# A change to a kernel

A Trainium2 kernel in Tile for eight cores. Each change is traced through the code before it is run; then its result is given, and at the end why.

## The inputs

From the reference program:

~~~python
kernel_name = 'mk_seq_postln_d1_jaxref_r2_9bd3cb'
~~~

The reference program's inputs, by name, type and shape, before any split over the cores:

~~~text
L0_attn_x: bfloat16 [4, 2048, 512]
L0_attn_band_importance: bfloat16 [1, 1024]
L0_attn_Wq: bfloat16 [512, 512]
L0_attn_bq: bfloat16 [512]
L0_attn_Wk: bfloat16 [512, 512]
L0_attn_bk: bfloat16 [512]
L0_attn_Wv: bfloat16 [512, 512]
L0_attn_bv: bfloat16 [512]
L0_attn_Wo: bfloat16 [512, 512]
L0_attn_bo: bfloat16 [512]
L0_attn_gamma: bfloat16 [512]
L0_attn_beta: bfloat16 [512]
L0_ffn_weight: bfloat16 [512, 512]
~~~

## The kernel

This version passes the check below.

~~~python
import numpy as np
from contextlib import ExitStack
from concourse import mybir
import concourse.bass as bass
BF = mybir.dt.bfloat16
F16 = mybir.dt.float16
I32 = mybir.dt.int32
F32 = mybir.dt.float32
ACT = mybir.ActivationFunctionType
OP = mybir.AluOpType
AX = mybir.AxisListType
ET = mybir.EngineType
D = 512
L = 2048
LB = 1024
HG = 4
KT = 16
QBS = [(0, 256), (256, 256), (512, 256), (768, 128), (896, 128)]
SCALE = 1.0 / float(np.sqrt(32.0))
EPS = 1e-5
RND = 192.0
RS = 1.0 / float(np.sqrt(512.0))
def input_shard_spec():
    return {"L0_attn_x": (("core_a", "core_b"), None, None)}
def _hadamard():
    h = np.array([[1.0]])
    while h.shape[0] < D:
        h = np.block([[h, h], [h, -h]])
    return h
class Jobs:
    STEP = 1810
    def __init__(self):
        self.items = []
        self.now = 0
        self.cur = 0
        self.done = set()
        self.dve = 0
        self.bank = 0
        self.spent = 0
        self.acc = 0
    def add(self, name, gen, lane=None, cost=1050, after=0):
        self.items.append([name, gen, after, lane, cost])
    def _step(self, item):
        try:
            pe, evac, rest, item[4] = next(item[1])
        except StopIteration:
            self.done.add(item[0]); print("JOB", item[0], self.now/1000)
            self.items.remove(item)
            return
        self.spent += pe
        self.cur += pe
        self.dve = max(self.dve, self.cur + 100) + evac
        if pe:
            self.bank = self.dve + 150
        self.dve += rest
        item[2] = self.dve + 150
    def begin(self, taken):
        self.now += self.STEP
        self.cur = self.now + taken
    def fill(self, limit, wait, cap):
        end = self.now + limit
        while True:
            lanes, pick, at = set(), None, end
            for it in self.items:
                if it[3] is not None and it[3] in lanes:
                    continue
                lanes.add(it[3])
                if not it[4]:
                    if it[2] <= end and self.dve - self.cur <= cap:
                        pick, at = it, self.cur
                        break
                    continue
                t = max(self.cur, it[2], self.bank)
                if t + it[4] <= end and t < at and t <= self.cur + wait and self.dve - t - it[4] <= cap + 300:
                    pick, at = it, t
            if pick is None:
                break
            self.cur = at
            self._step(pick)
    def need(self, name):
        while name not in self.done:
            self._step(next(it for it in self.items if it[0] == name))
    def flush(self):
        while self.items:
            self._step(self.items[0])
def kernel(tc, ins, outs):
    nc = tc.nc
    x = ins["L0_attn_x"]
    out = outs[0][:, :, :].flatten_outer_dims().rearrange("(r i p) d -> i p r d", r=8, p=128)
    ident_d = nc.inline_tensor(np.eye(128).astype(mybir.dt.np(BF)), name="ident_c")
    had_d = nc.inline_tensor(_hadamard().astype(mybir.dt.np(F16)), name="hada_c")
    with ExitStack() as st:
        E = st.enter_context
        cst = E(tc.sbuf_pool(name="cst", bufs=1))
        pp = E(tc.sbuf_pool(name="pp", bufs=12))
        wk = E(tc.sbuf_pool(name="wk", bufs=1))
        sm = E(tc.sbuf_pool(name="sm", bufs=4))
        gt = E(tc.sbuf_pool(name="gt", bufs=2))
        S_ps = E(tc.psum_pool(name="S_ps", bufs=3))
        A_ps = E(tc.psum_pool(name="A_ps", bufs=1))
        X_ps = E(tc.psum_pool(name="X_ps", bufs=1))
        E(tc.manual_schedule(engines={ET.PE, ET.Activation, ET.DVE, ET.Pool, ET.SP}))
        V, A, G, T = nc.vector, nc.scalar, nc.gpsimd, nc.tensor
        ident = cst.tile([128, 128], BF, name="ident")
        xr = cst.tile([128, 8, D], BF, name="xr")
        wf = cst.tile([128, 4, D], BF, name="wf")
        mwork = gt.tile([128, 8, D], BF, name="every")
        bcol = cst.tile([128, 3, 4], BF, name="bcol")
        wT = {n: cst.tile([128, 4, D], BF, name="wT_" + n) for n in "kqvof"}
        xT = cst.tile([128, 4, L], BF, name="xT")
        wkey = {"k": "L0_attn_Wk", "q": "L0_attn_Wq", "v": "L0_attn_Wv", "o": "L0_attn_Wo"}
        half = nc.sync.partition_id() % 2
        start = [half * 1024, 1024 - half * 1024]
        def load_wT(n, a, b):
            nc.sync.dma_start_transpose(out=wT[n][:, :, a:b], in_=ins[wkey[n]][a:b, :])
        def load_xT(a, b):
            o, r = a // 1024, a % 1024
            nc.sync.dma_start_transpose(out=xT[:, :, a:b], in_=x[0, bass.ds(start[o] + r, b - a), :])
        nc.scalar.dma_start(out=ident[:], in_=ident_d[:, :])
        wkq = gt.tile([128, 8, D], BF, name="every")
        for i, n in enumerate("kqv"):
            nc.scalar.dma_start(out=wkq[:, i, :], in_=ins[wkey[n]][0:128, :])
        work = mwork[0:1, 0:3, :].rearrange("p a d -> p (a d)")
        nc.gpsimd.dma_start(out=work[:, 0:LB], in_=ins["L0_attn_band_importance"][:, :])
        for i, nm in enumerate(("L0_attn_bk", "L0_attn_bq", "L0_attn_bv")):
            nc.gpsimd.dma_start(out=bcol[:, i, :], in_=ins[nm][:].rearrange("(c p) -> p c", p=128))
        ident16 = cst.tile([128, 128], F16, name="ident16")
        load_xT(0, 256)
        load_xT(256, 512)
        load_xT(512, 1024)
        load_xT(1024, 1536)
        load_xT(1536, 2048)
        for n in "kqv":
            load_wT(n, 128, 512)
        load_wT("o", 0, 512)
        nc.sync.dma_start(out=wf[:], in_=ins["L0_ffn_weight"][:, :].rearrange("(c p) d -> p c d", p=128))
        nc.sync.dma_start(out=xr[:], in_=x[0, bass.ds(start[0], 1024), :].rearrange("(t p) d -> p t d", p=128))
        hada_t = cst.tile([128, 4, D], F16, name="hada_t")
        nc.sync.dma_start(out=hada_t[:], in_=had_d[:, :].rearrange("(c p) d -> p c d", p=128))
        bc = cst.tile([128, 3, D], BF, name="bc")
        gamma, beta, bo_b = bc[:, 0, :], bc[:, 1, :], bc[:, 2, :]
        for i, nm in enumerate(("L0_attn_gamma", "L0_attn_beta", "L0_attn_bo")):
            nc.sync.dma_start(out=bc[:, i, :], in_=ins[nm][:].rearrange("(a d) -> a d", a=1).broadcast_to([128, D]))
        kT = cst.tile([128, HG, L], BF, name="kT")
        qT = cst.tile([128, HG, 1024], BF, name="qT")
        v = cst.tile([128, KT, 16, 33], BF, name="v")
        mcol = cst.tile([128, KT], F32, name="mcol")
        one = cst.tile([1, 1], BF, name="one")
        G.memset(one[:], 1.0)
        G.tensor_copy(ident16[:], ident[:])
        bqk = cst.tile([128, 2, 4], F32, name="bqk")
        wide = [False]
        def side(dt):
            if wide[0]:
                t = S_ps.tile([128, 1024], F32, name="S")
                f = t[:, 0:512]
            else:
                t = X_ps.tile([128, 512], F32, name="side")
                f = t[:, :]
            return f if dt == F32 else f.bitcast(dt)
        def f_tr(oc):
            def g():
                ps = side(BF)
                for c in range(4):
                    T.transpose(ps[:, c * 128:(c + 1) * 128], wf[:, oc, c * 128:(c + 1) * 128], ident[:])
                V.tensor_copy(wT["f"][:, :, oc * 128:(oc + 1) * 128], ps[:, 0:512].rearrange("p (c k) -> p c k", c=4))
                yield 280, 330, 0, 0
            return g()
        def proj_job(n, hg, a, b, act=False):
            dst, bi = (kT, 0) if n == "k" else (qT, 1)
            def g():
                ps = side(F32)[:, 0:b - a]
                for c in range(4):
                    T.matmul(ps, lhsT=wT[n][:, c, hg * 128:(hg + 1) * 128], rhs=xT[:, c, a:b], start=c == 0, stop=c == 3)
                if act:
                    A.activation(dst[:, hg, a:b], ps, ACT.Identity, bias=bqk[:, bi, hg:hg + 1])
                else:
                    V.tensor_scalar(dst[:, hg, a:b], ps, bqk[:, bi, hg:hg + 1], None, op0=OP.add)
                yield 2 * (b - a), 600, 0, 0
            return g()
        def v_job(hg, k4):
            def g():
                ps = side(F32)
                for i in range(4):
                    kt = k4 * 4 + i
                    for c in range(4):
                        T.matmul(ps[:, i * 128:(i + 1) * 128], lhsT=xT[:, c, kt * 128:(kt + 1) * 128], rhs=wT["v"][:, c, hg * 128:(hg + 1) * 128], start=c == 0, stop=c == 3)
                V.tensor_tensor(v[:, k4 * 4:(k4 + 1) * 4, hg * 4:(hg + 1) * 4, 0:32], ps.rearrange("p (i h d) -> p i h d", i=4, h=4),
                                mcol[:, k4 * 4:(k4 + 1) * 4].unsqueeze(2).unsqueeze(3).broadcast_to([128, 4, 4, 32]), op=OP.mult)
                yield 1100, 600, 0, 0
            return g()
        keep = mwork[0:1, 5:7, :].rearrange("p a d -> p (a d)")
        def mask_top():
            top = cst.tile([1, 8], BF, name="top8")
            G.memset(work[:, LB:LB + 8], 3.0e38)
            V.max(out=top[:], in_=work[:, 0:LB])
            V.memset(top[:, 3:8], 3.0e38)
            V.match_replace(out=work[:, 0:LB + 8], in_to_replace=top[:], in_values=work[:, 0:LB + 8], imm_value=-3.3e38)
            V.tensor_scalar(keep, work[:, 0:LB], -3.2e38, None, op0=OP.is_gt)
        def mask_job():
            ps = side(F32)
            for kt in range(8):
                T.matmul(ps[:, kt:kt + 1], lhsT=keep[:, kt * 128:(kt + 1) * 128], rhs=one[:], start=True, stop=True)
            mnat = cst.tile([128, 24], F32, name="mnat")
            V.memset(mnat[:], 1.0)
            V.tensor_copy(mnat[:, 0:8], ps[:, 0:8])
            V.tensor_copy(mnat[:, 16:24], ps[:, 0:8])
            hv = V.partition_id() % 2
            V.tensor_copy(mcol[:], mnat[:, bass.ds(hv * 8, 16)])
            G.tensor_copy(v[:, :, :, 32], mcol[:].unsqueeze(2).broadcast_to([128, KT, 16]))
            yield 560, 600, 300, 0
        J = Jobs()
        wide[0] = True
        junk = cst.tile([128, 512], BF, name="junk")
        V.memset(junk[:], 0.0)
        jexp = sm.tile([128, 1], F32, name="jexp")
        A.activation(jexp[:], junk[:, 0:1], ACT.Exp)
        acc = [A_ps.tile([128, 512], F32, name="acc")]
        def warm(n):
            for _ in range(n):
                T.matmul(acc[0][:, 264:512], lhsT=ident[:], rhs=junk[:, 0:248], start=True, stop=True, skip_group_check=True)
        def w_first(i, n):
            ps = side(BF)
            for c in range(4):
                T.transpose(ps[:, c * 128:(c + 1) * 128], wkq[:, i, c * 128:(c + 1) * 128], ident[:])
            A.copy(wT[n][:, :, 0:128], ps[:, 0:512].rearrange("p (c k) -> p c k", c=4))
        for _ in range(5):
            T.matmul(acc[0][:], lhsT=junk[:, 0:128], rhs=junk[:], start=True, stop=True)
        w_first(0, "k")
        w_first(1, "q")
        warm(4)
        G.tensor_copy(bqk[:], bcol[:, 0:2, :])
        mask_top()
        for g in (proj_job("k", 0, 0, 256, True), proj_job("q", 0, 0, 256, True)):
            for _ in g:
                pass
        w_first(2, "v")
        warm(2)
        J.add("k0a", proj_job("k", 0, 256, 512))
        J.done.add("k00")
        J.add("mask", mask_job())
        J.add("v00", v_job(0, 0))
        J.add("k01", proj_job("k", 0, 512, 1024))
        J.add("v01", v_job(0, 1))
        J.add("k02", proj_job("k", 0, 1024, 1536))
        J.add("v02", v_job(0, 2))
        J.add("k03", proj_job("k", 0, 1536, 2048))
        J.add("v03", v_job(0, 3))
        J.add("q0b", proj_job("q", 0, 256, 512))
        J.add("q0c", proj_job("q", 0, 512, 1024))
        cb = cst.tile([128, D], F32, name="cb")
        def o_job():
            bvr = wk.tile([128, 4, 128], BF, name="bvr", tag="tr0")
            G.tensor_copy(bvr[:], bcol[:, 2, :].unsqueeze(2).broadcast_to([128, 4, 128]))
            ps = side(F32)
            for c in range(4):
                T.matmul(ps, lhsT=bvr[:, c, :], rhs=wT["o"][:, c, :], start=c == 0, stop=c == 3)
            V.tensor_tensor(cb[:], ps, bo_b, op=OP.add)
            yield 1050, 600, 0, 0
        def f_job():
            for oc in range(4):
                wq = wf
                s = sm.tile([128, 4], F32, name="fs")
                V.tensor_reduce(s[:, 0:1], wq[:, oc, :], axis=AX.X, op=OP.add, apply_absolute_value=True)
                V.tensor_scalar(s[:, 1:2], s[:, 0:1], 1.0 / D, 1e-5, op0=OP.mult, op1=OP.max)
                V.tensor_scalar(s[:, 2:3], s[:, 1:2], 0.5, None, op0=OP.mult)
                V.tensor_scalar(s[:, 3:4], s[:, 1:2], -0.5, None, op0=OP.mult)
                a = wk.tile([128, D], BF, name="qq0")
                b = wk.tile([128, D], BF, name="qq1")
                V.tensor_scalar(a[:], wq[:, oc, :], s[:, 2:3], s[:, 1:2], op0=OP.is_gt, op1=OP.mult)
                V.tensor_scalar(b[:], wq[:, oc, :], s[:, 3:4], s[:, 1:2], op0=OP.is_lt, op1=OP.mult)
                V.tensor_tensor(wq[:, oc, :], a[:], b[:], op=OP.subtract)
                yield 0, 0, 2400, 280
                yield from f_tr(oc)
        for hg in range(1, 4):
            J.add("k%d0" % hg, proj_job("k", hg, 0, 512))
            J.add("q%da" % hg, proj_job("q", hg, 0, 512))
            J.add("v%d0" % hg, v_job(hg, 0))
            for i in range(1, 4):
                J.add("k%d%d" % (hg, i), proj_job("k", hg, i * 512, (i + 1) * 512))
                J.add("v%d%d" % (hg, i), v_job(hg, i))
            J.add("q%dc" % hg, proj_job("q", hg, 512, 1024))
            if hg == 2:
                J.add("o", o_job())
                J.add("f", f_job(), cost=0, after=45000)
        ctx = {}
        tail = [False]
        def rstd(mv, n):
            r = sm.tile([128, 4, 2], F32, name="rstd")
            var = mv[:, 0:n, 1]
            V.tensor_scalar(r[:, 0, 0:n], var, EPS, None, op0=OP.add)
            V.tensor_scalar(r[:, 1, 0:n], var, EPS, -0.5, op0=OP.add, op1=OP.mult)
            V.tensor_scalar(r[:, 2, 0:n].bitcast(I32), r[:, 0, 0:n].bitcast(I32), -0.5, float(0x5F3759DF), op0=OP.mult, op1=OP.add)
            for _ in range(2):
                V.tensor_tensor(r[:, 3, 0:n], r[:, 2, 0:n], r[:, 2, 0:n], op=OP.mult)
                V.tensor_tensor(r[:, 3, 0:n], r[:, 3, 0:n], r[:, 1, 0:n], op=OP.mult)
                V.scalar_tensor_tensor(r[:, 2, 0:n], r[:, 3, 0:n], 1.5, r[:, 2, 0:n], op0=OP.add, op1=OP.mult)
            return [r[:, 2, k:k + 1] for k in range(n)]
        def stats(src, mv):
            s6 = sm.tile([128, 6], F32, name="s6")
            V.bn_stats(out=s6[:], in_=src)
            V.bn_aggr(out=mv, in_=s6[:])
        def post_job(t0, n, cx):
            def w(shape, dt, nm, tag=None):
                tag = tag or nm
                return [wk.tile(shape, dt, name=nm + str((t0 + k) % 4), tag=tag + str((t0 + k) % 4)) for k in range(n)]
            def moments(nm):
                return sm.tile([128, 2, 2], F32, name=nm)
            K = range(n)
            xa = w([128, D], F32, "xa")
            y, z = w([128, D], F32, "y"), w([128, D], F32, "z")
            for k in K:
                G.tensor_tensor(xa[k][:], xr[:, t0 + k, :], cb[:], op=OP.add)
            mv1, mv2, mv3 = moments("mv1"), moments("mv2"), moments("mv3")
            cT = w([128, 4, 128], BF, "cT", "tr")
            for k in K:
                ps = side(BF)
                for c in range(4):
                    T.transpose(ps[:, c * 128:(c + 1) * 128], cx[:, k, c * 128:(c + 1) * 128], ident[:])
                V.tensor_copy(cT[k][:], ps[:, 0:512].rearrange("p (c k) -> p c k", c=4))
                yield 280, 330, 0, 280 if k < n - 1 else 1050
            for k in K:
                ps = side(F32)
                for c in range(4):
                    T.matmul(ps, lhsT=cT[k][:, c, :], rhs=wT["o"][:, c, :], start=c == 0, stop=c == 3)
                V.tensor_tensor(y[k][:], ps, xa[k][:], op=OP.add)
                G.tensor_tensor(xa[k][:], xr[:, t0 + k, :], beta, op=OP.add)
                stats(y[k][:], mv1[:, k, :])
                yield 1050, 600, 750, 1050 if k < n - 1 else 0
            r1 = rstd(mv1, n)
            yield 0, 0, 1300, 0
            for k in K:
                V.scalar_tensor_tensor(y[k][:], y[k][:], mv1[:, k, 0:1], gamma, op0=OP.subtract, op1=OP.mult)
                V.scalar_tensor_tensor(z[k][:], y[k][:], r1[k], xa[k][:], op0=OP.mult, op1=OP.add)
                stats(z[k][:], mv2[:, k, :])
                yield 0, 0, 2100, 0
            r2 = rstd(mv2, n)
            x1 = w([128, D], F16, "x1")
            for k in K:
                V.tensor_scalar(x1[k][:], z[k][:], mv2[:, k, 0:1], r2[k], op0=OP.subtract, op1=OP.mult)
            yield 0, 0, 1300 + 470 * n, 280
            zT = w([128, 4, 128], F16, "zT", "tr")
            for k in K:
                ps = side(F16)
                for c in range(4):
                    T.transpose(ps[:, c * 128:(c + 1) * 128], x1[k][:, c * 128:(c + 1) * 128], ident16[:])
                V.tensor_copy(zT[k][:], ps[:, 0:512].rearrange("p (c k) -> p c k", c=4))
                yield 280, 330, 0, 280 if k < n - 1 else 1050
            f = [sm.tile([128, 4], F32, name="f4") for _ in K]
            qq = w([128, D], BF, "qq")
            for k in K:
                ps = side(F32)
                for c in range(4):
                    T.matmul(ps, lhsT=zT[k][:, c, :], rhs=hada_t[:, c, :], start=c == 0, stop=c == 3)
                V.tensor_reduce(f[k][:, 0:1], ps, axis=AX.X, op=OP.max, apply_absolute_value=True)
                V.tensor_scalar(f[k][:, 1:2], f[k][:, 0:1], RS, 1e-5, op0=OP.mult, op1=OP.max)
                V.reciprocal(f[k][:, 2:3], f[k][:, 1:2])
                V.tensor_scalar(f[k][:, 2:3], f[k][:, 2:3], 7.0 * RS, None, op0=OP.mult)
                V.tensor_scalar(qq[k][:], ps, f[k][:, 2:3], RND, op0=OP.mult, op1=OP.add)
                V.tensor_scalar(f[k][:, 3:4], f[k][:, 1:2], 1.0 / 7.0, None, op0=OP.mult)
                yield 1050, 1900, 70, 1050 if k < n - 1 else 280
            qTt = w([128, 4, 128], BF, "qTt", "tr")
            for k in K:
                ps = side(BF)
                for c in range(4):
                    T.transpose(ps[:, c * 128:(c + 1) * 128], qq[k][:, c * 128:(c + 1) * 128], ident[:])
                V.tensor_scalar(qTt[k][:], ps[:, 0:512].rearrange("p (c k) -> p c k", c=4), RND, 7.0, op0=OP.subtract, op1=OP.min)
                yield 280, 450, 0, 280 if k < n - 1 else 1050
            for k in K:
                ps = side(F32)
                for c in range(4):
                    T.matmul(ps, lhsT=qTt[k][:, c, :], rhs=wT["f"][:, c, :], start=c == 0, stop=c == 3)
                V.scalar_tensor_tensor(y[k][:], ps, f[k][:, 3:4], x1[k][:], op0=OP.mult, op1=OP.add)
                stats(y[k][:], mv3[:, k, :])
                yield 1050, 600, 750, 1050 if k < n - 1 else 0
            r3 = rstd(mv3, n)
            o = w([128, D], BF, "o", "qq")
            for k in K:
                (V if tail[0] else G).tensor_scalar(o[k][:], y[k][:], mv3[:, k, 0:1], r3[k], op0=OP.subtract, op1=OP.mult)
            yield 0, 0, 1300, 0
            for k in K:
                every = gt.tile([128, 8, D], BF, name="every")
                with tc.collective(replica_groups=[list(range(8))], shared_outs=[every[:]], sems=1) as cc:
                    (recv,) = cc.sems
                    cc.remote_dma_broadcast_einops(every[:], o[k][:], remote_sem=recv, repeat="R p f -> S p R f")
                    cc.wait_inc(recv, 16, acquire=[every[:]])
                nc.sync.dma_start(out=out[t0 + k], in_=every[:])
            yield 0, 0, 0, 0
        order = [(0, 0), (0, 1), (0, 2), (1, 0), (1, 1), (2, 0), (3, 0), (2, 1), (3, 1), (1, 2), (2, 2), (3, 2)] + [(hg, qb) for qb in (3, 4) for hg in range(4)]
        steps = []
        for hg, qb in order:
            nk = 512 // QBS[qb][1]
            for k0 in range(0, KT, nk):
                steps.append((hg, qb, k0, nk))
        P = {}
        def qk(s):
            hg, qb, k0, nk = steps[s]
            q0, qn = QBS[qb]
            if hg == 0 and qb == 0 and k0 < 4:
                if k0 == 2:
                    J.need("k0a")
            else:
                J.need("k%d%d" % (hg, (k0 + nk - 1) // 4))
            if (hg, qb) != (0, 0):
                J.need("q%d%s" % (hg, ("b" if hg == 0 else "a") if q0 + qn <= 512 else "c"))
            Sx = [S_ps.tile([128, 1024], F32, name="S") for _ in range(2)]
            for k in range(nk):
                kt = k0 + k
                for h in range(4):
                    T.matmul(Sx[h // 2][:, (h % 2) * 512 + k * qn:(h % 2) * 512 + (k + 1) * qn], lhsT=kT[32 * h:32 * h + 32, hg, kt * 128:(kt + 1) * 128],
                             rhs=qT[32 * h:32 * h + 32, hg, q0:q0 + qn], start=True, stop=True, tile_position=(32 * h, 0))
            for hh in range(2):
                p = pp.tile([128, 1024], BF, name="p")
                A.activation(p[:], Sx[hh][:], ACT.Exp, scale=SCALE)
                P[s, hh] = p
        def av(s):
            hg, qb, k0, nk = steps[s]
            q0, qn = QBS[qb]
            if k0 == 0 and s:
                acc[0] = A_ps.tile([128, 512], F32, name="acc")
            nq = qn // 128
            a = acc[0][:, 0:nq * 132].rearrange("p (t h d) -> p t h d", t=nq, h=4)
            J.need("v%d%d" % (hg, k0 // 4))
            for k in range(nk):
                kt = k0 + k
                for h in range(4):
                    for t in range(nq):
                        o = (h % 2) * 512 + k * qn + t * 128
                        T.matmul(a[:, t, h, :], lhsT=P[s, h // 2][:, o:o + 128], rhs=v[:, kt, hg * 4 + h, :],
                                 start=kt == 0 and t == 0 and h == 0, stop=kt == KT - 1, skip_group_check=True)
            if k0 + nk == KT:
                if hg == 0:
                    ctx[qb] = wk.tile([128, nq, D], BF, name="ctx%d" % qb)
                rc = sm.tile([128, 2, 4], F32, name="rc")
                V.reciprocal(rc[:, 0:nq, :], a[:, :, :, 32])
                V.tensor_tensor(ctx[qb][:, :, hg * 128:(hg + 1) * 128].rearrange("p t (h d) -> p t h d", h=4), a[:, :, :, 0:32],
                                rc[:, 0:nq, :].unsqueeze(3).broadcast_to([128, nq, 4, 32]), op=OP.mult)
                if hg == 3:
                    J.need("o")
                    J.need("f")
                    J.add("post%d" % (q0 // 128), post_job(q0 // 128, nq, ctx[qb]), lane="post%d" % (q0 // 256 % 2), cost=280)
        def ends(s):
            return steps[s][2] + steps[s][3] == KT
        def warm_keep(s):
            J.spent -= 350
            if steps[s][2] + steps[s][3] < KT:
                while J.spent < -300 and J.cur < J.now + 1500:
                    T.matmul(acc[0][:, 264:512], lhsT=ident[:], rhs=junk[:, 0:248], start=False, stop=True, skip_group_check=True)
                    J.spent += 130
                    J.cur += 130
            J.spent = max(min(J.spent, 400), -400)
        N = len(steps)
        nav = 0
        first = {0: ("k0a", "mask"), 1: ("v00", "k01"), 2: ("v01",), 3: ("k02",), 4: ("v02",), 5: ("k03",), 6: ("v03",)}
        qk(0)
        for n in first.pop(0):
            J.need(n)
        for s in range(N):
            if s == 6:
                wide[0] = False
            if s + 1 < N:
                qk(s + 1)
            for n in first.pop(s + 1, ()):
                J.need(n)
            J.begin(500)
            k = 0
            if s < 8:
                while nav + 6 - s // 3 <= s + 1 and k < 2:
                    av(nav)
                    nav += 1
                    k += 1
                J.bank = J.dve = J.cur
                J.fill(2000, 2000, 1200)
            else:
                behind = nav < s - 2
                cap = 250 if any(ends(a) for a in range(nav, min(nav + 3, N))) else 1200
                J.fill(2020 - (410 if behind else 0), 250, cap)
                while nav < s and (J.cur + 410 <= J.now + 1950 or nav < s - 2):
                    if steps[nav][2] == 0 and J.cur < J.acc and nav >= s - 2:
                        break
                    av(nav)
                    nav += 1
                    J.cur += 410
                    if ends(nav - 1):
                        J.dve = J.acc = max(J.dve, J.cur) + 600
                J.fill(2020, 2000, cap)
                warm_keep(nav - 1)
        while nav < N:
            av(nav)
            nav += 1
        wide[0] = True
        tail[0] = True
        J.flush()
~~~

## The check

Each version is built for the chip and then run in the instruction-level simulator with its race detector on. The run must end, and the outputs must be finite and agree with the reference within bounds. A version can fail by a data race, a semaphore race, a deadlock, NaN or inf, wrong values, a read of memory that it has not written, or a refusal by the build. The simulator fills memory that was never written with NaN and refuses most reads of bytes that still belong to an earlier tile. Tile gives a tile its slot at its first write; tiles of one tag take their slots in the order in which the code first writes them, while other ready work may be reordered; a deadlock over slots is found when the kernel is built.

## Change 1, to the kernel above

~~~diff
--- before.py
+++ after.py
@@ -18,6 +18,7 @@
 QBS = [(0, 256), (256, 256), (512, 256), (768, 128), (896, 128)]
 SCALE = 1.0 / float(np.sqrt(32.0))
 EPS = 1e-5
+SAFE = 60.0
 RND = 192.0
 RS = 1.0 / float(np.sqrt(512.0))
 def input_shard_spec():
@@ -42,7 +43,7 @@
         self.items.append([name, gen, after, lane, cost])
     def _step(self, item):
         try:
-            pe, evac, rest, item[4] = next(item[1])
+            pe, evac, rest, item[4], *later = next(item[1])
         except StopIteration:
             self.done.add(item[0]); print("JOB", item[0], self.now/1000)
             self.items.remove(item)
@@ -53,7 +54,7 @@
         if pe:
             self.bank = self.dve + 150
         self.dve += rest
-        item[2] = self.dve + 150
+        item[2] = self.dve + 150 + sum(later)
     def begin(self, taken):
         self.now += self.STEP
         self.cur = self.now + taken
@@ -99,7 +100,8 @@
         S_ps = E(tc.psum_pool(name="S_ps", bufs=3))
         A_ps = E(tc.psum_pool(name="A_ps", bufs=1))
         X_ps = E(tc.psum_pool(name="X_ps", bufs=1))
-        E(tc.manual_schedule(engines={ET.PE, ET.Activation, ET.DVE, ET.Pool, ET.SP}))
+        manual = tc.manual_schedule(engines={ET.PE, ET.Activation, ET.DVE, ET.Pool, ET.SP})
+        manual.__enter__()
         V, A, G, T = nc.vector, nc.scalar, nc.gpsimd, nc.tensor
         ident = cst.tile([128, 128], BF, name="ident")
         xr = cst.tile([128, 8, D], BF, name="xr")
@@ -209,6 +211,50 @@
             V.tensor_copy(mcol[:], mnat[:, bass.ds(hv * 8, 16)])
             G.tensor_copy(v[:, :, :, 32], mcol[:].unsqueeze(2).broadcast_to([128, KT, 16]))
             yield 560, 600, 300, 0
+        top2 = cst.tile([128, 2, 4], F32, name="top2")
+        ones4 = cst.tile([128, 4], BF, name="ones4")
+        G.memset(ones4[:], 0.0)
+        for h in range(4):
+            G.memset(ones4[32 * h:32 * h + 32, h:h + 1], 1.0)
+        def bound_job(hg):
+            for nm in ["k%d%d" % (hg, i) for i in range(4)] + ["q%da" % hg if hg else "q0b", "q%dc" % hg]:
+                J.need(nm)
+            sq = [wk.tile([128, 1024], BF, name="sq%d" % i, tag="xa%d" % i) for i in range(3)]
+            for i in range(3):
+                src = qT[:, hg, :] if i == 2 else kT[:, hg, i * 1024:(i + 1) * 1024]
+                G.tensor_tensor(sq[i][:], src, src, op=OP.mult)
+            yield 0, 0, 0, 700, 9000
+            ps = side(F32)
+            for i in range(24):
+                T.matmul(ps[:, i * 4:(i + 1) * 4], lhsT=sq[i // 8][:, (i % 8) * 128:(i % 8 + 1) * 128], rhs=ones4[:], start=True, stop=True)
+            V.tensor_reduce(top2[:, 0, hg:hg + 1], ps[:, 0:64], axis=AX.X, op=OP.max)
+            V.tensor_reduce(top2[:, 1, hg:hg + 1], ps[:, 64:96], axis=AX.X, op=OP.max)
+            yield 700, 500, 0, 0
+        flag = cst.tile([1, 1], I32, name="flag")
+        def flag_job():
+            for hg in range(4):
+                J.need("b%d" % hg)
+            mine = cst.tile([128, 2], F32, name="mine")
+            V.tensor_reduce(mine[:], top2[:], axis=AX.X, op=OP.max)
+            every = cst.tile([128, 8, 2], F32, name="tops")
+            with tc.collective(replica_groups=[list(range(8))], shared_outs=[every[:]], sems=1) as cc:
+                (recv,) = cc.sems
+                cc.remote_dma_broadcast_einops(every[:], mine[:], remote_sem=recv, repeat="R p f -> S p R f")
+                cc.wait_inc(recv, 16, acquire=[every[:]])
+            yield 0, 0, 200, 0, 15000
+            m2 = cst.tile([128, 2], BF, name="m2")
+            with nc.allow_low_precision("a bound with a wide margin"):
+                V.tensor_reduce(m2[:], every[:].rearrange("p r f -> p f r"), axis=AX.X, op=OP.max)
+            yield 0, 0, 200, 200
+            ps = side(F32)
+            for i in range(2):
+                T.matmul(ps[0:1, i * 128:(i + 1) * 128], lhsT=m2[:, i:i + 1], rhs=ident[:], start=True, stop=True)
+            t2 = cst.tile([1, 4], F32, name="t2")
+            V.tensor_reduce(t2[:, 0:2], ps[0:1, 0:256].rearrange("p (i k) -> p i k", i=2), axis=AX.X, op=OP.max)
+            V.tensor_tensor(t2[:, 2:3], t2[:, 0:1], t2[:, 1:2], op=OP.mult)
+            V.tensor_scalar(t2[:, 3:4], t2[:, 2:3], (SAFE / SCALE) ** 2, None, op0=OP.is_le)
+            V.tensor_scalar(flag[:], t2[:, 3:4], -1.0, 1.0, op0=OP.mult, op1=OP.add)
+            yield 200, 400, 500, 0
         J = Jobs()
         wide[0] = True
         junk = cst.tile([128, 512], BF, name="junk")
@@ -248,6 +294,7 @@
         J.add("v03", v_job(0, 3))
         J.add("q0b", proj_job("q", 0, 256, 512))
         J.add("q0c", proj_job("q", 0, 512, 1024))
+        J.add("b0", bound_job(0), cost=0)
         cb = cst.tile([128, D], F32, name="cb")
         def o_job():
             bvr = wk.tile([128, 4, 128], BF, name="bvr", tag="tr0")
@@ -280,6 +327,7 @@
                 J.add("k%d%d" % (hg, i), proj_job("k", hg, i * 512, (i + 1) * 512))
                 J.add("v%d%d" % (hg, i), v_job(hg, i))
             J.add("q%dc" % hg, proj_job("q", hg, 512, 1024))
+            J.add("b%d" % hg, bound_job(hg), cost=0)
             if hg == 2:
                 J.add("o", o_job())
                 J.add("f", f_job(), cost=0, after=45000)
@@ -300,7 +348,14 @@
             s6 = sm.tile([128, 6], F32, name="s6")
             V.bn_stats(out=s6[:], in_=src)
             V.bn_aggr(out=mv, in_=s6[:])
-        def post_job(t0, n, cx):
+        def send(t, o):
+            every = gt.tile([128, 8, D], BF, name="every")
+            with tc.collective(replica_groups=[list(range(8))], shared_outs=[every[:]], sems=1) as cc:
+                (recv,) = cc.sems
+                cc.remote_dma_broadcast_einops(every[:], o, remote_sem=recv, repeat="R p f -> S p R f")
+                cc.wait_inc(recv, 16, acquire=[every[:]])
+            nc.sync.dma_start(out=out[t], in_=every[:])
+        def post_job(t0, n, cx, xrow, emit):
             def w(shape, dt, nm, tag=None):
                 tag = tag or nm
                 return [wk.tile(shape, dt, name=nm + str((t0 + k) % 4), tag=tag + str((t0 + k) % 4)) for k in range(n)]
@@ -310,7 +365,7 @@
             xa = w([128, D], F32, "xa")
             y, z = w([128, D], F32, "y"), w([128, D], F32, "z")
             for k in K:
-                G.tensor_tensor(xa[k][:], xr[:, t0 + k, :], cb[:], op=OP.add)
+                G.tensor_tensor(xa[k][:], xrow(k), cb[:], op=OP.add)
             mv1, mv2, mv3 = moments("mv1"), moments("mv2"), moments("mv3")
             cT = w([128, 4, 128], BF, "cT", "tr")
             for k in K:
@@ -324,7 +379,7 @@
                 for c in range(4):
                     T.matmul(ps, lhsT=cT[k][:, c, :], rhs=wT["o"][:, c, :], start=c == 0, stop=c == 3)
                 V.tensor_tensor(y[k][:], ps, xa[k][:], op=OP.add)
-                G.tensor_tensor(xa[k][:], xr[:, t0 + k, :], beta, op=OP.add)
+                G.tensor_tensor(xa[k][:], xrow(k), beta, op=OP.add)
                 stats(y[k][:], mv1[:, k, :])
                 yield 1050, 600, 750, 1050 if k < n - 1 else 0
             r1 = rstd(mv1, n)
@@ -379,13 +434,9 @@
                 (V if tail[0] else G).tensor_scalar(o[k][:], y[k][:], mv3[:, k, 0:1], r3[k], op0=OP.subtract, op1=OP.mult)
             yield 0, 0, 1300, 0
             for k in K:
-                every = gt.tile([128, 8, D], BF, name="every")
-                with tc.collective(replica_groups=[list(range(8))], shared_outs=[every[:]], sems=1) as cc:
-                    (recv,) = cc.sems
-                    cc.remote_dma_broadcast_einops(every[:], o[k][:], remote_sem=recv, repeat="R p f -> S p R f")
-                    cc.wait_inc(recv, 16, acquire=[every[:]])
-                nc.sync.dma_start(out=out[t0 + k], in_=every[:])
+                emit(k, o[k][:])
             yield 0, 0, 0, 0
+        J.add("flag", flag_job(), cost=0, after=105000)
         order = [(0, 0), (0, 1), (0, 2), (1, 0), (1, 1), (2, 0), (3, 0), (2, 1), (3, 1), (1, 2), (2, 2), (3, 2)] + [(hg, qb) for qb in (3, 4) for hg in range(4)]
         steps = []
         for hg, qb in order:
@@ -438,7 +489,7 @@
                 if hg == 3:
                     J.need("o")
                     J.need("f")
-                    J.add("post%d" % (q0 // 128), post_job(q0 // 128, nq, ctx[qb]), lane="post%d" % (q0 // 256 % 2), cost=280)
+                    J.add("post%d" % (q0 // 128), post_job(q0 // 128, nq, ctx[qb], lambda k: xr[:, q0 // 128 + k, :], lambda k, o: send(q0 // 128 + k, o)), lane="post%d" % (q0 // 256 % 2), cost=280)
         def ends(s):
             return steps[s][2] + steps[s][3] == KT
         def warm_keep(s):
@@ -488,6 +539,60 @@
         while nav < N:
             av(nav)
             nav += 1
+        J.need("flag")
+        unsafe = nc.values_load(flag[0:1, 0:1], min_val=0, max_val=1)
         wide[0] = True
         tail[0] = True
         J.flush()
+        manual.__exit__(None, None, None)
+        wide[0] = False
+        with tc.If(unsafe > 0):
+            again = xT[:, 0:2, :].rearrange("p c (a d) -> p (c a) d", d=D)
+            mrow = xT[0:1, 2, :]
+            mcb = sm.tile([128, KT], BF, name="mcb")
+            V.tensor_copy(mcb[:], mcol[:])
+            for i in range(4):
+                ps = side(F32)
+                for k in range(4):
+                    T.matmul(ps[0:1, k * 128:(k + 1) * 128], lhsT=mcb[:, i * 4 + k:i * 4 + k + 1], rhs=ident[:], start=True, stop=True)
+                V.tensor_scalar(mrow[:, i * 512:(i + 1) * 512], ps[0:1, :], 1.0, 3.0e38, op0=OP.subtract, op1=OP.mult)
+            onerow = junk[0:1, 0:128]
+            V.memset(onerow, 1.0)
+            with tc.For_i(0, 8, 1) as t:
+                cxf = wk.tile([128, 1, D], BF, name="cxf", tag="ctx3")
+                qs = wk.tile([128, HG, 128], BF, name="qs", tag="ctx4")
+                V.tensor_copy(qs[:], qT[:, :, bass.ds(t * 128, 128)])
+                for hd in range(16):
+                    hg, h = hd // 4, hd % 4
+                    S = [S_ps.tile([128, 1024], F32, name="S") for _ in range(2)]
+                    m = sm.tile([128, 4], F32, name="rowmax")
+                    for i in range(2):
+                        for u in range(2):
+                            o = S[i][:, u * 512:(u + 1) * 512]
+                            a = i * 1024 + u * 512
+                            T.matmul(o, lhsT=onerow, rhs=mrow[:, a:a + 512], start=True, stop=False)
+                            T.matmul(o, lhsT=qs[32 * h:32 * h + 32, hg, :], rhs=kT[32 * h:32 * h + 32, hg, a:a + 512], start=False, stop=True, tile_position=(32 * h, 0))
+                        V.tensor_reduce(m[:, i:i + 1], S[i][:], axis=AX.X, op=OP.max)
+                    V.tensor_tensor(m[:, 2:3], m[:, 0:1], m[:, 1:2], op=OP.max)
+                    V.tensor_scalar(m[:, 3:4], m[:, 2:3], -SCALE, None, op0=OP.mult)
+                    a = A_ps.tile([128, 512], F32, name="acc")
+                    for i in range(2):
+                        p = pp.tile([128, 1024], BF, name="p")
+                        A.activation(p[:], S[i][:], ACT.Exp, scale=SCALE, bias=m[:, 3:4])
+                        ps = side(BF)
+                        for k in range(8):
+                            T.transpose(ps[:, k * 128:(k + 1) * 128], p[:, k * 128:(k + 1) * 128], ident[:])
+                        pT = pp.tile([128, 1024], BF, name="p")
+                        V.tensor_copy(pT[:], ps)
+                        for k in range(8):
+                            T.matmul(a[:, 0:33], lhsT=pT[:, k * 128:(k + 1) * 128], rhs=v[:, i * 8 + k, hd, :], start=i == 0 and k == 0, stop=i == 1 and k == 7)
+                    rc = sm.tile([128, 1], F32, name="rc1")
+                    V.reciprocal(rc[:], a[:, 32:33])
+                    V.tensor_scalar(cxf[:, 0, hd * 32:(hd + 1) * 32], a[:, 0:32], rc[:], None, op0=OP.mult)
+                for _ in post_job(0, 1, cxf, lambda k: xr[:, bass.ds(t, 1), :].rearrange("p a d -> p (a d)"),
+                                  lambda k, o: V.tensor_copy(again[:, bass.ds(t, 1), :].rearrange("p a d -> p (a d)"), o)):
+                    pass
+            for t in range(8):
+                o = wk.tile([128, D], BF, name="again", tag="qq%d" % (t % 4))
+                V.tensor_copy(o[:], again[:, t, :])
+                send(t, o[:])
~~~

### Trace

1. Hunks in order.
- `SAFE = 60.0`: a constant.
- `_step`: accepts an optional fifth yielded value, added to the ready time `item[2]`.
- `manual_schedule`: entered by hand instead of through the ExitStack, left before the tail.
- New SBUF: `top2` [128,2,4], `ones4`, and `bound_job` with `sq0..2` [128,1024] BF under tags `xa0..xa2` of `wk` (bufs=1); PSUM through `side`.
- `flag_job`: an eight-core broadcast of `mine` into `tops`, then a flag.
- `b0` to `b3` are added with cost=0 and after=0; `flag` with cost=0 and after=105000.
- `post_job`: takes `xrow` and `emit`; the send moves into `send`.
- End: `J.need("flag")`, `values_load`, flush, schedule closed, then `tc.If` with `For_i`, reusing `xT`, `junk`, `ctx3`, `ctx4`, `xa`, `qq`.

2. `_step` and constants. `pe, evac, rest, item[4], *later = next(item[1])` gives an empty list for the old four-value yields, so `sum(later)` is 0 there. No change for old jobs.

3. `sq` slot size. [128,1024] BF is 2048 bytes per partition; `xa` is [128,512] F32, also 2048. The tags do not grow. With bufs=1, each tag has one slot, so `sq0` of b1 can be written only after every access to `sq0` of b0.

4. Operands of `bound_job`. The Pool engine multiplies SBUF by SBUF, which is legal. The matmul contracts 128 partitions of `sq` with `ones4` and gives [128,4] at columns up to 96 of one bank. `ones4` is zeroed and then set per 32-partition block. Both `top2` planes are written for each hg before `flag_job` reads them, by its `J.need("b%d" % hg)`. These close.

5. When do the first halves of b0 to b3 run? In `fill`, an item with cost 0 hits `if it[2] <= end and self.dve - self.cur <= cap: pick, at = it, self.cur; break`, regardless of earlier picks and of whether `cur` is past `end`.
At s=0: now=1810, cur=dve=2310, end=3810. `v01` is a candidate, but b0 overrides it. b0 calls need on k02, k03, q0b, q0c (1024+1024+512+1024): cur=5894, dve=6594. Its ready time is 6594+150+9000=15744.
Loop again: b1 has it[2]=0 ≤ 3810 and dve−cur=700 ≤ 1200, so it is picked. Six projections: cur=12038, dve=12738, ready 21888.
b2 follows: cur=18182, dve=18882, ready 28032. b3: cur=24326, dve=25026, ready 34176.
So all four first halves are emitted in the first fill. The Pool order is sq(b0), sq(b1), sq(b2), sq(b3), while none of the matmuls reading `sq` has been emitted.

6. What does that Pool order wait for? sq(b1) waits for the b0 matmuls, sq(b2) for b1's, sq(b3) for b2's, because each tag has one slot. Every later Pool instruction stands behind sq(b3), since Pool is among the engines of `manual_schedule`; the Trainium skill's PSUM page states that the GpSimd queue is strict FIFO.
Question: does any PE instruction emitted before b2's matmuls need Pool work emitted after sq(b3)? The mask column of `v` (`G.tensor_copy(v[:, :, :, 32], ...)`) was emitted before s=0, by `first.pop(0)`. It is ahead of the chain. `o_job` is the other candidate: `G.tensor_copy(bvr[:], ...)` and then `T.matmul(ps, lhsT=bvr[:, c, :], ...)`.

7. When is `o` issued relative to b2's second half (ready 28032)?
- s=1 to s=7: one job per fill, as bank lands beyond end: v02, v03, v10, v11, v12, v13, v20. At s=7, b0 could start at 15744 but v20 starts at 14980.
- av: nav reaches 5 by s=7.
- s=8: now=16290, cur=16790, bank=16930, end 17900 since behind. b0's matmuls at 16930, ending 17630. av5.
- s=9: now=18100. v21 at 18600, ending within 19710. av6.
- s=10: the first fill's end is 21520; v22 at 20550 would end at 21600, so none. av7 ends a block; the second fill takes v22 at 20820. bank=22770.
- s=11: the first fill is blocked by bank (22770 > 22470). av8, 9, 10 bring cur to 23040. In the second fill b1 fits exactly: 23040+700=23740=end. v23 does not fit.
- s=12: av11; then v23 at 24490, ending 25540 ≤ 25550. bank=26440.
- s=13: av12; `o` at 26440 would end at 27490 > 27360, so none; b2 is not ready.
- s=14: now=27150, cur=27650, end=29170. b2's t=28032 exceeds cur+wait=27900. `o` has t=27650, ending 28700, and is the next item. It is picked.
Thus `o` goes out at s=14, before b2's matmuls. `warm_keep` changes `cur` only after the fills, and `begin` resets it, so the trip is unaffected.

8. The cycle. On PE, the `o` matmul precedes b2's matmuls. It waits for `bvr`, which is on Pool behind sq(b3). sq(b3) needs the single slots of `xa0..xa2`, held by sq(b2) until b2's matmuls have read them. Those stand on PE behind the `o` matmul. The cycle is PE(o) → Pool(bvr) → Pool(sq b3) → PE(b2) → PE(o), and nothing breaks it: bufs=1 and both engines keep the written order. The finding is a deadlock over slots, of the kind the build finds.

9. The remaining places, briefly. `flag_job` puts every[:] in its own `cst` tile and waits with `cc.wait_inc(recv, 16, acquire=...)` before the reduce, so the read is ordered. `m2` is BF under `allow_low_precision`. The lambdas capture `q0` of one `av` call, so late binding is harmless. `side(BF)` in the `If` yields 1024 bf16, one bank, which fits eight transposes. `again` and `mrow` reuse `xT` after its last projections. With moderate inputs the `If` body is not run, so its arithmetic would hardly be reached.

10. Weighing. The only certain fault is the cycle of step 8. It rests on the picker's numbers, with a 382-unit margin between `o` (27650) and b2 (28032), and on Pool keeping its written order under `manual_schedule`, whose body is not printed. If Pool could move `bvr` ahead, the cycle would dissolve. The forecast is a deadlock found when the kernel is built.

Verdict before the run: it deadlocks (chance of passing: 9 in 100).

### Result

The version deadlocked.

~~~text
concourse.bass_interp.DeadlockException: Deadlock detected!
Tile sq0_455 (needed by I-458, InstTensorTensor from kernel.py::225) is waiting for a slot of tag 'xa0' of pool 'wk' (bufs=1); all of that tag's slots are held by sq0_413.
If the tiles on a line above must be live at the same time, raise bufs= for their tag or give some of them another tag.
Core 0, ins I-459, InstTensorTensor from kernel.py::225 deadlocked waiting for instruction I-458, InstTensorTensor from kernel.py::225 to start in instruction I-459
Core 0, ins I-460, InstTensorTensor from kernel.py::225 deadlocked waiting for instruction I-459, InstTensorTensor from kernel.py::225 to start in instruction I-460
Core 0, ins I-1107, InstTensorCopy from kernel.py::301 deadlocked waiting for instruction I-460, InstTensorTensor from kernel.py::225 to start in instruction I-1107
Core 0, ins I-1109, InstMatmult from kernel.py::304 deadlocked waiting for instruction I-1107, InstTensorCopy from kernel.py::301 to complete in instruction I-1109
Core 0, ins I-1110, InstMatmult from kernel.py::304 deadlocked waiting for instruction I-1107, InstTensorCopy from kernel.py::301 to complete in instruction I-1110
Core 0, ins I-1110, InstMatmult from kernel.py::304 deadlocked waiting for instruction I-1109, InstMatmult from kernel.py::304 to start in instruction I-1110
Core 0, ins I-1111, InstMatmult from kernel.py::304 deadlocked waiting for instruction I-1110, InstMatmult from kernel.py::304 to start in instruction I-1111
Core 0, ins I-1112, InstMatmult from kernel.py::304 deadlocked waiting for instruct
~~~

## Trying a fix

Step 8 found this cycle: `sq0_455` waits for `xa0`, held by `sq0_413`; I-1107 is `bvr`, I-1109 the `o` matmul, and the message is cut afterwards. The unlaned `bound_job` items must take turns, and finish before `post_job` reuses their `xa` tags.

~~~diff
--- before.py
+++ after.py
@@ -295,5 +295,5 @@
         J.add("q0b", proj_job("q", 0, 256, 512))
         J.add("q0c", proj_job("q", 0, 512, 1024))
-        J.add("b0", bound_job(0), cost=0)
+        J.add("b0", bound_job(0), lane="bound", cost=0)
         cb = cst.tile([128, D], F32, name="cb")
         def o_job():
@@ -328,5 +328,5 @@
                 J.add("v%d%d" % (hg, i), v_job(hg, i))
             J.add("q%dc" % hg, proj_job("q", hg, 512, 1024))
-            J.add("b%d" % hg, bound_job(hg), cost=0)
+            J.add("b%d" % hg, bound_job(hg), lane="bound", cost=0)
             if hg == 2:
                 J.add("o", o_job())
@@ -490,4 +490,6 @@
                     J.need("o")
                     J.need("f")
+                    for i in range(4):
+                        J.need("b%d" % i)
                     J.add("post%d" % (q0 // 128), post_job(q0 // 128, nq, ctx[qb], lambda k: xr[:, q0 // 128 + k, :], lambda k, o: send(q0 // 128 + k, o)), lane="post%d" % (q0 // 256 % 2), cost=280)
         def ends(s):
~~~

With one lane, each `sq` write on Pool follows the previous group's matmuls in the written order, so `bvr` no longer stands behind a slot that frees later. The loop of needs keeps `post_job` off unfinished `sq` tiles. No memory is added. The remaining risk is a fault the deadlock hid, in the `flag_job` collective, the register load or the `If` with its sends; the operands traced there look sound, so a pass is more likely than not. Chance of passing: 66 in 100.

The patched version passed the check.

The run confirms that the deadlock is gone; the patched version was not run on a chip. The shared lane cures the fault: a group's multiplies are now written after the matmuls of the group before it, for which the single slots make them wait in any case. It gives up only the early emission of later groups, and keeps the bound and the flag. The loop of `J.need` calls before `post_job` guards the other user of these tags; no run tested it alone, so it is not proven.

## Why change 1 failed

A tile that takes a one-slot tag waits for every reader of the tile before it. A reader that is emitted later is not yet a deadlock. If that reader stands, on an engine that keeps written order, behind work that needs a later instruction of the engine on which the new tile's write waits, and that engine keeps written order too, nothing can free the slot. The rule comes from the message and from the code: `bufs=1`, and Pool and PE under `manual_schedule`.

Before the change only `post_job` used the `xa` tags. Its lanes `post0` and `post1` split by the same tiles as the tags do, so no two jobs that shared an `xa` slot could interleave in `fill`.

On a chip. The build stops while the instructions are being ordered, so no program exists and nothing reaches a chip.

The trace in hindsight. The forecast was right, and by the real cause. Steps 5, 6 and 8 decided it.

Step 7 goes wrong from the av calls of s=11 on. "av8, 9, 10 bring cur to 23040": three times 410 from 22220 gives 23450. "b1 fits exactly": it would end at 24150, past 23740; it goes out at s=12 at 24030. "v23 at 24490": it goes out at s=13 at 25840. "bank=26440" is 27790, set at s=13. "`o` at 26440 would end at 27490" falls with it. "s=13: av12" is false too: after v23 `cur` is 26940, 26940+410=27350 is past `now + 1950` = 27290, and `nav < s - 2` (12 < 11) does not hold, so no av goes out at s=13. At s=14 "`o` has t=27650, ending 28700": 27790, ending 28840.

Step 10's "382-unit margin" is 242. The order of `o` before b2 survives.

Step 10's doubt whether Pool could move `bvr` ahead is settled by the run: the copy waits for the multiply before it to start.

To carry over. When a generator job split by a yield writes single-slot tiles before the yield and emits their readers after it, check whether the picker can start a second such job in between. Then look for other work whose operand on the stalled engine is needed ahead of those readers.
